# A change to a kernel

A Trainium2 kernel in raw Bass. Each change is traced through the code before it is run; then its result is given, and at the end why.

## The inputs

The reference program's inputs, by name, type and shape:

~~~text
x: float32 [4, 256, 256]
fside_BxS2xS2_0: float32 [4, 256, 256]
ctx_1024: float32 [4, 256, 128]
L0_attn_w_kv_a: float32 [256, 320]
L0_attn_q_a_gamma: float32 [192]
L0_attn_w_qb: float32 [192, 3072]
L0_attn_kv_a_gamma: float32 [64]
L0_attn_w_kvb: float32 [64, 4096]
L0_attn_w_o: float32 [2048, 256]
L0_ffn_router_w: float32 [32, 256]
L0_ffn_e_bias: float32 [32]
L0_ffn_W_gate: float32 [32, 256, 128]
L0_ffn_W_up: float32 [32, 256, 128]
L0_ffn_W_down: float32 [32, 128, 256]
L0_ffn_shared_gate: float32 [256, 256]
L0_ffn_shared_up: float32 [256, 256]
L0_ffn_shared_down: float32 [256, 256]
~~~

## The kernel

This version passes the check below. Parts that the changes do not touch are left out, as marked.

~~~python
from contextlib import ExitStack
import concourse.bass as bass
from concourse import mybir
ALU = mybir.AluOpType
ACT = mybir.ActivationFunctionType
AX = mybir.AxisListType
F32 = mybir.dt.float32
BF16 = mybir.dt.bfloat16
U32 = mybir.dt.uint32
P = 128
B, S, D = 4, 256, 256
NT = B * S // P
NJ = S // P
KD = D // P
NH, DN, DR, DV, QL, KL = 16, 128, 64, 128, 192, 64
DQK = KL + DR
HC = 4
GH = 4
NHU = B * NH
E, TOPK, NG, TKG = 32, 4, 8, 3
# ... lines 21 to 24 left out
XG = 4
NG_E = E // XG
XR = 64
NPAIR = E // 2
# ... lines 29 to 32 left out
FINISH = ("combine", 0), ("mix", 5), ("combine", 1), ("mix", 6), ("combine", 2), ("combine", 3), ("mix", 7), (
# ... lines 34 to 39 stand in the diff
NOSLOT = 4096.0
# ... lines 41 to 47 left out
NLATE = NPAIR + len(MIXED) * P
# ... lines 49 to 55 left out
    ("r_choose", 1), ("r_weights", 2), ("r_pos", 4), ("r_slots", 1)) + tuple((f"scatter{i}", 4) for i in range(NJ * TOPK))
# ... lines 57 to 63 stand in the diff
    ("x_scale", ("s_gate", 0)), ("x_scale", ("s_up", 0)), ("x_scale", ("r_weights", 2)),
# ... lines 65 to 71 left out
SCATTER_AFTER = ("x_qscale", "x_round", "x_qT", "x_mm", "x_smooth2", "x_scale2", "x_back2", "x_qscale2")
# ... lines 73 to 92 stand in the diff
            at += FRONT_NEXT
    units = [(NJ * b + j, c) for b in range(B) for c in range(NH // HC) for j in range(NJ)]
    ahead = 3
    def late(kind, b):
        return ("scatter", b, int(kind[7:])) if kind.startswith("scatter") else (kind, b)
    for b in range(B):
# ... lines 99 to 101 left out
        at = 4 * NH * (b + 1) + Y_AT
# ... lines 103 to 109 left out
        for kind, gap in CROSS_AND_ROUTE:
            at += gap if b < B - 2 else min(gap, 3)
# ... lines 112 to 120 stand in the diff
        for what in ODD_SLOT if hn % 2 else EVEN_SLOT:
# ... lines 122 to 146 left out
    for kind, _ in CROSS_AND_ROUTE:
# ... lines 148 to 169 left out
    steps += [("gather", t) for t in range(NT) if t not in MIXED]
    steps += FINISH
# ... lines 172 to 180 stand in the diff
    "s_gate": [("sg", 1)], "s_up": [("su", 1)], "s_down": [("sd", 1)],
    "xpT": [("xpT", 1)], "gate_up": [("gu", 1)], "hidT": [("hidT", 1)], "down": [("dn", 1)],
    "mix": [("mix", 1)],
}
class Ring:
    def __init__(self, steps):
        self.at = {}
# ... lines 188 to 190 left out
        for step in steps:
# ... lines 192 to 196 left out
            for name, empties in ITEMS.get(step[0], []):
# ... lines 198 to 201 left out
                    n += 1
# ... lines 203 to 210 stand in the diff
    y_dram = nc.dram_tensor("expert_out", (E * XR, D), F32, kind="Internal").ap()
    with ExitStack() as stack:
        def sb(name, shape, dt=F32):
            return stack.enter_context(nc.sbuf_tensor(name, shape, dt))
        def sem(name):
            return stack.enter_context(nc.semaphore(name))
# ... lines 217 to 219 left out
        cst = sb("consts", [P, NCONST])
        id_bf = sb("ident_bf16", [P, P], BF16)
        tri_bf = sb("tri_bf16", [P, P], BF16)
        ones_bf = sb("ones_bf16", [P, P], BF16)
# ... lines 224 to 235 stand in the diff
        reg_b = sb("region_b", [P, 8192])
# ... lines 237 to 248 stand in the diff
        kT = reg_h[:, 1024:2048].rearrange("p (b m) -> p b m", b=B)
        qn0 = reg_h[:, 2048:3072].rearrange("p (t m) -> p t m", t=NT)
        qn1 = reg_h[:, 3072:4096].rearrange("p (t m) -> p t m", t=NT)
# ... lines 252 to 255 left out
        def home(e):
            s = e % NHOME
            if s < SLOTS_A:
                r, o = reg_a, s * WE
            elif s < SLOTS_A + SLOTS_B:
                r, o = reg_b, (s - SLOTS_A) * WE
            else:
                r, o = reg_c, (s - SLOTS_A - SLOTS_B) * WE
            return r[:, o:o + WE]
        def gate_up_of(e):
            return home(e)[:, 0:2 * KD * I].rearrange("p (k m) -> p k m", k=KD)
        def down_of(e):
            return home(e)[:, 2 * KD * I:WE]
        reg_t = sb("region_t", [P, 3072])
        reg_r = sb("region_r", [P, 2048])
        wkva = reg_b[:, 6144:6784].rearrange("p (k n) -> p k n", k=KD)
# ... lines 272 to 276 left out
        hE = reg_r[:, 0:512].rearrange("p (u q) -> p u q", u=2)
# ... lines 278 to 284 stand in the diff
        qa = reg_r[:, 0:1024].rearrange("p (i d) -> p i d", i=4)
        gu = reg_r[:, 1024:2048].rearrange("p (i d) -> p i d", i=4)
        late = reg_r[:, 1024:1024 + NLATE]
        meta = reg_r[:, 1024 + NLATE:1024 + NLATE + 9 * NPAIR].rearrange("p (i m) -> p i m", i=NPAIR)
# ... lines 289 to 295 stand in the diff
        kr = sb("k_rope_tmp", [P, 2, DR])
        qs = sb("q_chunk", [P, 2, HC * DQK])
# ... lines 298 to 302 left out
        mv = sb("mean_var", [P, 3, NT, 2])
# ... lines 304 to 311 stand in the diff
        sm = sb("smooth", [P, B, 36])
        qb = sb("q_bf16", [P, 4, D], BF16)
# ... lines 314 to 316 left out
        h3T = sb("h_moeT", [P, B, KD, S])
# ... lines 318 to 325 left out
        chosen = sb("chosen", [P, NT, E], BF16)
        slotf = sb("slot_f32", [P, 4, NJ * TOPK])
# ... lines 328 to 339 stand in the diff
        bank_emptied = [sem(f"bank_emptied{k}") for k in range(NBANK)]
# ... lines 341 to 347 left out
        sg = {n: sem(n) for n in names}
        scattered = [sem(f"scattered{b}") for b in range(B)]
        y_stored = [sem(f"y_stored{g}") for g in range(NG_E)]
        gathered = [sem(f"gathered{i}") for i in range(8)]
# ... lines 352 to 354 left out
        ident = c_(C_ID, P)
        masks = c_(C_MASK, 2 * P)
        def bank(item):
            return psum[:, ring.at[item][0], :]
        def wait_empty(eng, item):
            k, before, _, _ = ring.at[item]
            if before:
                eng.wait_ge(bank_emptied[k], before)
        def wait_filled(eng, item):
            k, _, filled, _ = ring.at[item]
            eng.wait_ge(bank_filled[k], filled)
        def wait_emptied(eng, item):
            k, _, _, after = ring.at[item]
            eng.wait_ge(bank_emptied[k], after)
        def fills(ins, item):
            ins.then_inc(bank_filled[ring.at[item][0]], 1)
        def empties(ins, item):
            ins.then_inc(bank_emptied[ring.at[item][0]], 1)
        step_no = {}
        for step in steps:
# ... lines 375 to 379 left out
        q_order = [step for step in steps if step[0] == "qT"]
# ... lines 381 to 417 stand in the diff
            for i in range(NZ):
                sp.dma_start(xz[:, n * i:n * (i + 1)], zeros[:, 0:n]).then_inc(sg["xp_zeroed"], 16)
            for p in range(NH // 2):
                wait_emptied(sp, ("prepM", p))
            for e in range(SLOTS_A + 5):
                load_expert(e)
            wait_filled(sp, ("fused", NT - 1))
# ... lines 425 to 432 left out
            wait_emptied(sp, ("h2", B - 1))
            sp.wait_ge(sg["meta_zeroed"], 1)
            sp.dma_start(late, consts[:, NCONST:NCONST + NLATE]).then_inc(ld["late"], 16)
# ... lines 436 to 442 left out
            for side in range(2):
                sp.dma_start(meta[side * XR:side * XR + CAP], slots[side, :, :, W_TOK:]).then_inc(ld["meta"], 16)
# ... lines 445 to 449 left out
            for e in range(NHOME, E):
                if (e - NHOME) % XG == 0:
                    wait_filled(sp, ("dn", (e - NHOME) // XG))
# ... lines 453 to 458 left out
            for i, (_, t) in enumerate(FINISH):
                sp.wait_ge(sg["combined"], i + 1)
                sp.dma_start(ov[:, t, :], xres[:, t, :]).then_inc(sg["out_stored"], 16)
            sp.wait_ge(sg["out_stored"], 16 * NT)
        @block.tensor
        def _(pe):
            def mm(out_, lhsT, rhs, first=True, last=True):
                return nc.tensor.matmul(out_, lhsT, rhs, start=first, stop=last)
# ... lines 467 to 470 left out
            def turn(out_, in_, idn=None):
                return nc.tensor.transpose(out_, in_, ident if idn is None else idn)
            def bf(item):
                return bank(item).bitcast(BF16)
            for step in steps:
                kind, a = step[0], step[1:]
                if kind == "setup":
                    pe.wait_ge(ld["consts"], 16)
                elif kind == "hT":
                    t, = a
                    pe.wait_ge(sg["h_ready"], nth("ln1_stats", t // NJ) + 1)
# ... lines 482 to 485 left out
                elif kind == "fused":
                    t, = a
                    if t == 0:
                        pe.wait_ge(ld["wkva"], 16)
# ... lines 490 to 495 left out
                elif kind == "latT":
                    t, = a
                    pe.wait_ge(sg["lat_ready"], t + 1)
                    wait_empty(pe, step)
# ... lines 500 to 538 stand in the diff
                    wait_empty(pe, step)
                    for i in range(HC):
# ... lines 541 to 545 left out
                elif kind == "scores":
                    hn, = a
                    b, n = hn // NH, hn % NH
                    if n == 0:
                        for j in range(NJ):
                            wait_emptied(pe, ("latT", NJ * b + j))
                    if n % HC == 0:
                        for j in range(NJ):
                            wait_emptied(pe, ("qT", NJ * b + j, n // HC))
# ... lines 555 to 559 left out
                    mm(o[:, P:3 * P], q[:, P:2 * P], kT[:, b, :]).then_inc(sg["scores_ready"], 1)
# ... lines 561 to 586 left out
                elif kind in ("y_first", "y_last"):
# ... lines 588 to 594 left out
                    for i in range(n) if kind == "y_first" else range(n, NH // 2):
                        last = mm(bank(item)[:, 0:D], oT[:, (t // NJ) % 2, i, (t % 2) * P:(t % 2 + 1) * P],
# ... lines 597 to 635 stand in the diff
                    pe.wait_ge(sg["h_ready"], nth("x_stats", b) + 1)
# ... lines 637 to 642 left out
                elif kind == "x_back":
                    b, = a
                    for item, src in ((("xs", b), xsT), (("ws", b), wsT)):
                        if item[0] == "xs":
                            wait_emptied(pe, ("xT", b))
                        else:
                            pe.wait_ge(sg["scaledT_w"], b + 1)
# ... lines 650 to 719 left out
                elif kind == "r_T":
# ... lines 721 to 728 left out
                    fills(last, item)
# ... lines 730 to 736 stand in the diff
                        for k in range(KD):
                            last = mm_halves(bank(item)[:, j * E:(j + 1) * E], h3T[:, b, k, j * P:(j + 1) * P],
                                      rwT[:, k, :], k == 0, k == KD - 1)
                    fills(last, item)
                elif kind == "r_pos":
# ... lines 742 to 751 left out
                    fills(last, item)
                elif kind in ("s_gate", "s_up"):
# ... lines 754 to 760 stand in the diff
                        for k in range(KD):
                            last = mm(bank(item)[:, oh_ * 256:(oh_ + 1) * 256],
                                      shT[:, i, k, oh_ * P:(oh_ + 1) * P], h3T[:, b, k, :], k == 0, k == KD - 1)
                    fills(last, item)
# ... lines 765 to 771 stand in the diff
                        for k in range(2):
                            last = mm(bank(item)[:, j * 256:(j + 1) * 256], act_s[:, b % 2, k, j * P:(j + 1) * P],
                                      shT[:, 2, k, :], k == 0, k == 1)
                    fills(last, item)
                elif kind == "xpT":
# ... lines 777 to 783 left out
                    fills(last, step)
# ... lines 785 to 791 stand in the diff
                        pe.wait_ge(sg["padding_ready"], 1)
# ... lines 793 to 831 left out
        def _(act):
            def copy(out_, in_, scale=1.0):
                return nc.scalar.activation(out_, in_, ACT.Copy, scale=scale)
            for step in steps:
# ... lines 836 to 854 left out
                elif kind == "latT":
                    t, = a
                    wait_filled(act, step)
# ... lines 858 to 869 stand in the diff
                    wait_filled(act, step)
                    if u >= 2:
# ... lines 872 to 878 stand in the diff
                    wait_filled(act, step)
                    C = (NH // HC) * b + c
                    if C >= 2:
                        act.wait_ge(sg["scores_ready"], HC * (C - 1))
# ... lines 883 to 892 left out
                elif kind == "probsT" and a[0] % 2 != PT_DVE:
# ... lines 894 to 897 left out
                    copy(probsT[:, hn % 4, :], ps_pt[:, 0:384]).then_inc(sg["probsT_copied"], 1)
                elif kind == "pv" and a[0] % 2 == 1:
# ... lines 900 to 905 left out
                    if b == 1 and i0 == 0:
# ... lines 907 to 928 stand in the diff
# ... lines 929 to 958 left out
                elif kind == "x_scale2":
# ... lines 960 to 962 left out
                    copy(xsT[:, 0:256], gu[:, 3, :], sm[:, b, 22:23]).then_inc(sg["scaledT_a"], 1)
# ... lines 964 to 1025 left out
        def _(dve):
            v = nc.vector
            chain = [0]
            def link(ins):
                chain[0] += 1
                ins.then_inc(sg["dve_chain"], 1)
                dve.wait_ge(sg["dve_chain"], chain[0])
# ... lines 1033 to 1045 left out
            for step in steps:
# ... lines 1047 to 1050 left out
                elif kind == "ln1_stats":
                    b, = a
                    dve.wait_ge(ld[f"x{b}"], 16)
                    ln_stats(0, b)
                elif kind == "ln1_norm":
# ... lines 1056 to 1060 left out
                    if b == 0:
                        dve.wait_ge(ld["consts"], 16)
                        v.tensor_copy(id_bf[:], ident)
                        v.tensor_copy(tri_bf[:], c_(C_TRI, P)).then_inc(sg["consts_ready"], 1)
# ... lines 1065 to 1078 stand in the diff
                    kp = fused_s[:, QL + KL:QL + KL + DR]
                    o = (t % NJ) * DR
                    v.tensor_tensor(kr[:, 0, :], kp, c_(C_COS + o, DR), ALU.mult)
                    link(v.tensor_tensor(kr[:, 1, :].rearrange("p (two x) -> p two x", two=2)[:, ::-1, :],
# ... lines 1083 to 1101 stand in the diff
                    u = nth(*step)
# ... lines 1103 to 1112 left out
                    v.tensor_tensor(qp, qp,
                                    c_(C_COS + o, DR).rearrange("p (o x) -> p o x", o=1).broadcast_to([P, HC, DR]),
                                    ALU.mult).then_inc(sg["rope_parts"], 1)
# ... lines 1116 to 1141 left out
                elif kind == "y_add":
# ... lines 1143 to 1146 left out
                    if t == NT - 1:
# ... lines 1148 to 1158 stand in the diff
                    b, = a
# ... lines 1160 to 1167 left out
                elif kind == "x_T":
# ... lines 1169 to 1171 left out
                    link(v.tensor_reduce(sm[:, b, 0:2], bank(item).rearrange("p (k t) -> p k t", k=KD), AX.X, ALU.max,
                                         apply_absolute_value=True))
                    v.scalar_tensor_tensor(sm[:, b, 2:4], sm[:, b, 0:2], EPS_Q, rden[:, b, 0:2], ALU.max, ALU.mult
                                           ).then_inc(sg["ratio_ready"], 1)
                elif kind == "x_smooth":
                    b, = a
# ... lines 1178 to 1188 stand in the diff
                    b, = a
                    for i, item in enumerate((("xs", b), ("ws", b))):
                        wait_filled(dve, item)
                        last = v.tensor_reduce(sm[:, b, 10 + 2 * i:12 + 2 * i],
                                               bank(item).rearrange("p (j d) -> p j d", j=2), AX.X, ALU.max,
                                               apply_absolute_value=True)
                    link(last)
                    link(v.tensor_scalar(sm[:, b, 10:14], sm[:, b, 10:14], EPS_Q, 1.0 / QMAX, ALU.max, ALU.mult))
                    v.reciprocal(sm[:, b, 14:18], sm[:, b, 10:14]).then_inc(sg["inv_ready"], 1)
                elif kind == "x_round":
# ... lines 1199 to 1204 left out
                    v.tensor_scalar(qb[:], qa, ROUND, ROUND, ALU.add, ALU.subtract).then_inc(sg["q_ready"], 1)
# ... lines 1206 to 1214 left out
                elif kind == "x_gate":
# ... lines 1216 to 1220 left out
                    v.scalar_tensor_tensor(sm[:, b, 19:20], sm[:, b, 18:19], EPS_Q, rden[:, b, 2:3], ALU.max,
                                           ALU.mult).then_inc(sg["ratio2_ready"], 1)
                elif kind == "x_smooth2":
                    b, = a
                    dve.wait_ge(sg["smooth_root2"], b + 1)
# ... lines 1226 to 1232 stand in the diff
                    item = ("as", b)
                    wait_filled(dve, item)
                    link(v.tensor_reduce(sm[:, b, 23:27], bank(item).rearrange("p (i m) -> p i m", i=4), AX.X, ALU.max,
                                         apply_absolute_value=True))
                    link(v.tensor_scalar(sm[:, b, 23:27], sm[:, b, 23:27], EPS_Q, 1.0 / QMAX, ALU.max, ALU.mult))
                    v.reciprocal(sm[:, b, 27:31], sm[:, b, 23:27]).then_inc(sg["inv2_ready"], 1)
                elif kind == "x_round2":
# ... lines 1240 to 1245 left out
                    v.tensor_scalar(fb, fa, ROUND, ROUND, ALU.add, ALU.subtract).then_inc(sg["q2_ready"], 1)
                elif kind == "x_mm2":
# ... lines 1248 to 1258 left out
                    if b == B - 1:
                        v.memset(meta, 0.0).then_inc(sg["meta_zeroed"], 1)
# ... lines 1261 to 1263 left out
                elif kind == "r_norm":
                    b, = a
                    if b >= 2:
                        dve.wait_ge(scattered[b - 2], 16 * NJ * TOPK)
                        wait_filled(dve, ("h3T", b - 2))
                    ln_normalise(2, b, nth("r_stats", b), lambda j: h3[:, b % 2, j, 0:D])
# ... lines 1270 to 1282 stand in the diff
                    lo = rt[:, 1, 0:2 * n2].rearrange("p (g two) -> p g two", two=2)
# ... lines 1284 to 1381 left out
                    empties(v.scalar_tensor_tensor(es[:, 1, :], es[:, 0, :], 1.0, bank(("sg", b)),
                                                   ALU.add, ALU.mult), ("sg", b))
# ... lines 1384 to 1436 left out
                elif kind == "combine":
# ... lines 1438 to 1441 left out
                    for k in range(TOPK):
                        n = (t % 2) * TOPK + k
                        dve.wait_ge(gathered[n], 16 * (t // 2 + 1))
                        ins = v.scalar_tensor_tensor(xres[:, t, :], gbuf[:, n, :], wtok[:, t, k:k + 1],
# ... lines 1446 to 1450 left out
        def _(pool):
            g = nc.gpsimd
            chain = [0]
            def link(ins):
                chain[0] += 1
                ins.then_inc(sg["pool_chain"], 1)
                pool.wait_ge(sg["pool_chain"], chain[0])
            for step in steps:
# ... lines 1459 to 1513 left out
                elif kind == "gather":
                    t, = a
                    if t == 0:
                        pool.wait_ge(sg["gather_ready"], B)
# ... lines 1518 to 1521 left out
                    for k in range(TOPK):
                        n = (t % 2) * TOPK + k
                        g.indirect_dma_start(
                            out=gbuf[:, n, :], out_offset=None, in_=y_dram,
                            in_offset=bass.IndirectOffsetOnAxis(ap=gath[:, t, k:k + 1], axis=0),
                            bounds_check=E * XR - 1, oob_is_err=False).then_inc(gathered[n], 16)
def shape_constants():
    import numpy as np
    c = np.zeros((P, NCONST + NLATE), np.float32)
    i = np.arange(P)
    c[:, C_ID:C_ID + P] = np.eye(P)
    c[:, C_MASK + P:C_MASK + 2 * P] = np.where(i[None, :] > i[:, None], -1e30, 0.0)
    c[:, C_TRI:C_TRI + P] = i[:, None] < i[None, :]
    freq = (1.0 / np.float32(10000.0) ** (np.arange(0, DR, 2, dtype=np.float32) / np.float32(DR))).astype(np.float32)
    for j in range(NJ):
        angle = (np.arange(P, dtype=np.float32) + np.float32(j * P))[:, None] * freq[None, :]
        cos, sin = np.cos(angle).astype(np.float32), np.sin(angle).astype(np.float32)
        o = j * DR
        c[:, C_COS + o:C_COS + o + DR] = np.concatenate([cos, cos], 1)
        c[:, C_SIN + o:C_SIN + o + DR] = np.concatenate([sin, -sin], 1)
    c[:, C_I32:C_I32 + E] = np.arange(E)
    c[:, C_I8:C_I8 + NG] = np.arange(NG)
    c[:, C_SLOT0:C_SLOT0 + E] = np.arange(E) * CAP
    c[:, C_TOKEN:C_TOKEN + NT] = np.arange(NT)[None, :] * P + i[:, None]
# ... lines 1546 to 1554 stand in the diff
    from concourse import mybir as _mybir
# ... lines 1556 to 1563 stand in the diff
    args.append(nc.dram_tensor("out_0_dram", (B, S, D), F32, kind="ExternalOutput").ap())
# ... lines 1565 to 1567 left out
~~~

## The check

Each version is built for the chip and then run in the instruction-level simulator with its race detector on. The run must end, and the outputs must be finite and agree with the reference within bounds. A version can fail by a data race, a semaphore race, a deadlock, NaN or inf, wrong values, a read of memory that it has not written, or a refusal by the build. The simulator fills memory that was never written with NaN and refuses most reads of bytes that still belong to an earlier tile.

## Change 1, to the kernel above

~~~diff
--- before.py
+++ after.py
@@ -34,6 +34,8 @@
     "combine", 4)
 I = 128
 WE = 2 * KD * I + D
+NVEC = QL + KL + E
+NFOLD = QL + 2 * KL + D
 SM_SCALE = 1.0 / float(DN + DR) ** 0.5
 EPS_LN, EPS_RMS, EPS_Q, QMAX = 1e-5, 1e-6, 1e-6, 127.0
 ROUND = 12582912.0
@@ -57,7 +59,7 @@
 EVEN_SLOT = ("scores", 0, "norm", 1, "q", "probsT", 2, "qT", 3)
 ODD_SLOT = ("norm", "scores", "rope", 0, "probsT", 1, "pv", 2, 3)
 Y_AT, WX_AT, WX_FIRST = 19, 55, 11
-PREP_AT = (5, 12)
+PREP_AT = (4, 0), (5, 3), (6, 10), (7, 13)
 FRONT_AT, FRONT_GAPS, FRONT_NEXT = (6, 36, 50), (0, 2, 5, 8), 4
 FILL = (
     ("x_stats", ("r_groups", 2)), ("x_norm", ("r_best", 2)), ("x_T", ("r_choose", 2)),
@@ -73,20 +75,14 @@
 def plan():
     places = [[] for _ in range(4 * NHU + 200)]
     steps = [("setup",), ("ln1_stats", 0), ("ln1_norm", 0), ("hT", 0), ("hT", 1), ("fused", 0), ("fused", 1),
-             ("prepT", 0), ("latents", 0), ("prepT", 1), ("latents", 1), ("latT", 0), ("prepM", 0),
-             ("prepT", 2), ("latT", 1), ("prepT", 3), ("prepM", 1), ("prepT", 4), ("prepT", 5), ("q", 0, 0),
-             ("rope", 0, 0), ("q", 1, 0), ("prepM", 2), ("rope", 1, 0), ("prepT", 6), ("prepT", 7), ("qT", 0, 0),
-             ("prepM", 3), ("prepT", 8), ("ln1_stats", 1), ("prepT", 9), ("qT", 1, 0), ("q", 0, 1), ("ln1_norm", 1),
-             ("prepM", 4), ("prepT", 10), ("rope", 0, 1), ("prepT", 11)]
-    places[0] += [("prepM", 5)]
-    for p, at in zip((6, 7), PREP_AT):
-        places[at].append(("prepT", 2 * p))
-        places[at + 1].append(("prepT", 2 * p + 1))
-        places[at + 3].append(("prepM", p))
+             ("latents", 0), ("latents", 1), ("prepM", 0), ("latT", 0), ("prepM", 1), ("latT", 1),
+             ("q", 0, 0), ("rope", 0, 0), ("q", 1, 0), ("rope", 1, 0), ("prepM", 2), ("prepM", 3),
+             ("qT", 0, 0), ("qT", 1, 0), ("q", 0, 1), ("rope", 0, 1)]
+    for p, at in PREP_AT:
+        places[at].append(("prepM", p))
     for b, at in zip((1, 2, 3), FRONT_AT):
-        if b > 1:
-            places[at - 4].append(("ln1_stats", b))
-            places[at - 2].append(("ln1_norm", b))
+        places[at - 4].append(("ln1_stats", b))
+        places[at - 2].append(("ln1_norm", b))
         for t in (2 * b, 2 * b + 1):
             for kind, gap in zip(("hT", "fused", "latents", "latT"), FRONT_GAPS):
                 places[at + gap].append((kind, t))
@@ -112,9 +108,6 @@
             if b == B - 2 and kind.startswith("scatter"):
                 break
             places[at].append(late(kind, b))
-    places[4 * 5 + 1].append(("rwT",))
-    for i in range(3):
-        places[4 * (6 + i) + 1].append(("shT", i))
     steps += [("attention",)]
     for hn in range(NHU):
         u = hn // 2 + ahead
@@ -172,9 +165,8 @@
     return steps
 ITEMS = {
     "hT": [("hT", 1)], "fused": [("fused", 1)], "latT": [("latT", 1)],
-    "prepT": [("prepT", 1)], "prepM": [("prepM", 1)],
+    "prepM": [("prepM", 1)],
     "q": [("q", 1)], "qT": [("qT", 1)], "y_first": [("y", 1)],
-    "wx": [("fsT", 1), ("cxT", 1)], "rwT": [("rwT", 1)], "shT": [("shT", 1)],
     "x_T": [("xT", 1)], "x_back": [("xs", 1), ("ws", 1)], "x_qT": [("xqT", 1), ("xb", 1)],
     "x_mm": [("h1", 1)], "x_back2": [("as", 1)], "x_qT2": [("aqT", 1), ("wb", 1)], "x_mm2": [("h2", 1)],
     "r_T": [("h3T", 1)], "r_logit": [("logit", 1)], "r_pos": [("pos", 1)],
@@ -203,8 +195,7 @@
                 self.at[(name,) + step[1:]] = (k, emptied[k], filled[k] + 1, emptied[k] + empties)
                 filled[k] += 1
                 emptied[k] += empties
-def decoder_layer(nc, x, fside, ctx_w, w_kv_a, q_gamma, w_qb, kv_gamma, w_kvb, w_o, router_w, e_bias,
-                  w_gate, w_up, w_down, sh_gate, sh_up, sh_down, consts, out):
+def decoder_layer(nc, x, w_kv_a, vectors, fold, rope0, rope1, fside_t, ctx_t, router_t, shared_t, experts, consts, out):
     steps = plan()
     ring = Ring(steps)
     xp_dram = nc.dram_tensor("expert_rows", (SLOTS, XW), F32, kind="Internal").ap()
@@ -224,12 +215,11 @@
         xres = sb("x_residual", [P, NT, D])
         neg_half = sb("neg_half", [P, 1])
         pos_half = sb("pos_half", [P, 1])
-        gam_q = sb("gamma_q", [P, QL])
-        gam_kv = sb("gamma_kv", [P, KL])
-        bias_e = sb("e_bias", [P, E])
+        vec = sb("vectors", [P, NVEC])
+        gam_q, gam_kv, bias_e = vec[:, 0:QL], vec[:, QL:QL + KL], vec[:, QL + KL:]
         w_mo = sb("w_folded_out", [P, NH // 2, D])
-        fs = sb("fside", [P, B, 2, D])
-        cx = sb("ctx", [P, B, 2, I])
+        fsT = sb("fsideT", [P, B, 512])
+        cxT = sb("ctxT", [P, B, 256])
         rwT = sb("router_wT", [P, KD, E])
         shT = sb("shared_wT", [P, 3, KD, D])
         reg_a = sb("region_a", [P, 6912])
@@ -237,12 +227,12 @@
         reg_c = sb("region_c", [P, 4096])
         reg_g = sb("region_g", [P, 4096])
         reg_h = sb("region_h", [P, 4096])
-        wq0 = reg_a[:, 0:NH * DN].rearrange("p (h m) -> p h m", h=NH)
-        wkq = reg_a[:, 2048:6144].rearrange("p (h m) -> p h m", h=NH)
-        wo = reg_b[:, 0:4096].rearrange("p (h d) -> p h d", h=NH)
+        def folded(h):
+            c, o = h // HC, (h % HC) * NFOLD
+            return reg_b[:, o:o + NFOLD] if c == NH // HC - 1 else reg_a[:, c * HC * NFOLD + o:c * HC * NFOLD + o + NFOLD]
         qT = reg_b[:, 4096:6144].rearrange("p (c h t) -> p c h t", c=2, h=HC)
-        wf0 = reg_c[:, 0:2048].rearrange("p (h m) -> p h m", h=NH)
-        wf1 = reg_c[:, 2048:4096].rearrange("p (h m) -> p h m", h=NH)
+        wf0 = reg_c[:, 0:2048].rearrange("p (c m) -> p c m", c=NH // HC)
+        wf1 = reg_c[:, 2048:4096].rearrange("p (c m) -> p c m", c=NH // HC)
         oT = reg_g[:, :].rearrange("p (b i t) -> p b i t", b=2, i=NH // 2)
         xpT = reg_g[:, 0:KD * (SLOTS + XR - CAP)].rearrange("p (k s) -> p k s", k=KD)
         kv = reg_h[:, 0:1024].rearrange("p (t m) -> p t m", t=NT)
@@ -278,7 +268,6 @@
         hET = reg_r[:, 512:1024].rearrange("p (u q) -> p u q", u=2)
         hn_f = reg_r[:, 0:512].rearrange("p (j d) -> p j d", j=NJ)
         hT_f = reg_r[:, 512:1024].rearrange("p (i m) -> p i m", i=2)
-        wT = reg_g[:, 2048:3328].rearrange("p (i m) -> p i m", i=4)
         fused_s = reg_r[:, 1024:1344]
         sq = reg_r[:, 1408:1664]
         qn = reg_r[:, 1664:1664 + 2 * QL].rearrange("p (i m) -> p i m", i=2)
@@ -289,7 +278,6 @@
         wsel = reg_r[:, 1600:1600 + 5 * NPAIR].rearrange("p (m i) -> p m i", m=5)
         onehot = reg_b[:, 2048:8192].rearrange("p (i t) -> p i t", i=NPAIR)
         zeros = reg_g[:, 3584:4096]
-        rw = reg_g[:, 3328:3584]
         ssq = sb("sum_squares", [P, NT, 2])
         rrms = sb("rrms", [P, NT, 2])
         weps = sb("rms_eps", [P, NT, 2])
@@ -304,8 +292,6 @@
         rstd = sb("rstd", [P, 3, NT])
         vtmp = sb("var_eps", [P, 3, NT])
         h2 = sb("h_cross", [P, NJ, D])
-        fsT = sb("fsideT", [P, 512])
-        cxT = sb("ctxT", [P, 256])
         xsT = sb("x_scaledT", [P, 512])
         wsT = sb("w_scaledT", [P, 512])
         rden = sb("rden", [P, B, 3])
@@ -328,12 +314,10 @@
         scat = sb("slot_scatter", [P, NT, TOPK], U32)
         gath = sb("slot_gather", [P, NT, TOPK], U32)
         wtok = sb("token_weights", [P, NT, TOPK])
-        h3T_flat = h3T[:].rearrange("p b k t -> p (b k t)")
-        shw = h3T_flat[:, 0:1536].rearrange("p (i o d) -> p i o d", i=3, o=2)
         gbuf = reg_b[:, 0:2048].rearrange("p (n d) -> p n d", n=8)
-        ld = {k: sem("ld_" + k) for k in ("consts", "x0", "x1", "x2", "x3", "wkva", "gam", "fs", "cx", "rw", "sh", "bias", "late", "meta")}
-        ld_fold = [sem(f"ld_fold{i}") for i in range(2)]
-        ld_rope_cols = [sem(f"ld_rope_cols{i}") for i in range(2)]
+        ld = {k: sem("ld_" + k) for k in ("consts", "x0", "x1", "x2", "x3", "wkva", "vec", "fs", "cx", "rw", "sh", "late", "meta")}
+        ld_fold = [sem(f"ld_fold{c}") for c in range(NH // HC)]
+        ld_rope_cols = sem("ld_rope_cols")
         ld_experts = [sem(f"ld_experts{g}") for g in range(E // XG)]
         ld_rows = [sem(f"ld_rows{i}") for i in range(NS // 2)]
         bank_filled = [sem(f"bank_filled{k}") for k in range(NBANK)]
@@ -381,37 +365,28 @@
         @block.sync
         def _(sp):
             def load_expert(e):
-                s = ld_experts[e // XG]
-                w = gate_up_of(e)
-                sp.dma_start(w[:, :, 0:I], w_gate[e].rearrange("(k p) i -> p k i", p=P)).then_inc(s, 16)
-                sp.dma_start(w[:, :, I:], w_up[e].rearrange("(k p) i -> p k i", p=P)).then_inc(s, 16)
-                sp.dma_start(down_of(e), w_down[e]).then_inc(s, 16)
-            xt = x.rearrange("b (j p) d -> b p j d", p=P)
-            sp.dma_start(xres[:, 0:2, :], xt[0]).then_inc(ld["x0"], 16)
+                sp.dma_start(home(e), experts[:, e]).then_inc(ld_experts[e // XG], 16)
+            def load_fold(c):
+                n = HC * NFOLD
+                dst = reg_b[:, 0:n] if c == NH // HC - 1 else reg_a[:, c * n:(c + 1) * n]
+                sp.dma_start(dst, fold[:, c]).then_inc(ld_fold[c], 16)
+            sp.dma_start(xres[:, 0:2, :], x[:, 0:2]).then_inc(ld["x0"], 16)
             sp.dma_start(cst[:], consts[:, 0:NCONST]).then_inc(ld["consts"], 16)
-            sp.dma_start(wkva[:], w_kv_a.rearrange("(k p) n -> p k n", p=P)).then_inc(ld["wkva"], 16)
-            sp.dma_start(gam_q[:], q_gamma.partition_broadcast(P)).then_inc(ld["gam"], 16)
-            sp.dma_start(gam_kv[:], kv_gamma.partition_broadcast(P)).then_inc(ld["gam"], 16)
-            wqh = w_qb.rearrange("p (h m) -> p h m", h=NH)
-            kvh = w_kvb.rearrange("p (h m) -> p h m", h=NH)
-            woh = w_o.rearrange("(h p) d -> p h d", p=P)
-            for i in range(2):
-                hs = slice(i * NH // 2, (i + 1) * NH // 2)
-                sp.dma_start(wkq[0:KL, hs], kvh[:, hs]).then_inc(ld_fold[i], 16)
-                sp.dma_start(wq0[:, hs], wqh[0:P, hs, 0:DN]).then_inc(ld_fold[i], 16)
-                sp.dma_start(wkq[KL:P, hs, 0:DN], wqh[P:QL, hs, 0:DN]).then_inc(ld_fold[i], 16)
-                sp.dma_start(wo[:, hs], woh[:, hs]).then_inc(ld_fold[i], 16)
-                sp.dma_start(wf0[:, hs, KL:], wqh[0:P, hs, DN:]).then_inc(ld_rope_cols[i], 16)
-                sp.dma_start(wf1[0:KL, hs, KL:], wqh[P:QL, hs, DN:]).then_inc(ld_rope_cols[i], 16)
-            sp.dma_start(xres[:, 2:4, :], xt[1]).then_inc(ld["x1"], 16)
-            sp.dma_start(xres[:, 4:6, :], xt[2]).then_inc(ld["x2"], 16)
-            sp.dma_start(xres[:, 6:8, :], xt[3]).then_inc(ld["x3"], 16)
-            sp.dma_start(fs[:], fside.rearrange("b (o p) d -> p b o d", p=P)).then_inc(ld["fs"], 16)
-            sp.dma_start(cx[:], ctx_w.rearrange("b (o p) i -> p b o i", p=P)).then_inc(ld["cx"], 16)
-            sp.dma_start(rw[0:E, :], router_w).then_inc(ld["rw"], 16)
-            sp.dma_start(bias_e[:], e_bias.partition_broadcast(P)).then_inc(ld["bias"], 16)
-            for i, w in enumerate((sh_gate, sh_up, sh_down)):
-                sp.dma_start(shw[:, i], w.rearrange("(o p) d -> p o d", p=P)).then_inc(ld["sh"], 16)
+            sp.dma_start(wkva, w_kv_a).then_inc(ld["wkva"], 16)
+            sp.dma_start(vec[:], vectors).then_inc(ld["vec"], 16)
+            load_fold(0)
+            sp.dma_start(wf0[:, :, HC * KL:], rope0).then_inc(ld_rope_cols, 16)
+            sp.dma_start(wf1[0:KL, :, HC * KL:], rope1).then_inc(ld_rope_cols, 16)
+            load_fold(1)
+            sp.dma_start(xres[:, 2:4, :], x[:, 2:4]).then_inc(ld["x1"], 16)
+            load_fold(2)
+            load_fold(3)
+            sp.dma_start(xres[:, 4:6, :], x[:, 4:6]).then_inc(ld["x2"], 16)
+            sp.dma_start(xres[:, 6:8, :], x[:, 6:8]).then_inc(ld["x3"], 16)
+            sp.dma_start(fsT[:], fside_t).then_inc(ld["fs"], 16)
+            sp.dma_start(cxT[:], ctx_t).then_inc(ld["cx"], 16)
+            sp.dma_start(rwT[:], router_t).then_inc(ld["rw"], 16)
+            sp.dma_start(shT[:], shared_t).then_inc(ld["sh"], 16)
             sp.wait_ge(sg["zeros_ready"], 1)
             xz = xp_dram.rearrange("(p a) d -> p (a d)", p=P)
             n = SLOTS * XW // P // NZ
@@ -500,39 +475,31 @@
                     turn(bank(step)[:, 0:P], qn[:, t % 2, 0:P])
                     turn(bank(step)[:, P:2 * P], kv[:, t, :])
                     fills(turn(bank(step)[0:64, 2 * P:3 * P], qn[:, t % 2, P:QL]), step)
-                elif kind == "prepT":
-                    h, = a
-                    if h % (NH // 2) == 0:
-                        pe.wait_ge(ld_fold[h // (NH // 2)], 16 * 4)
-                    wait_empty(pe, step)
-                    turn(bank(step)[:, 0:P], wq0[:, h, :])
-                    turn(bank(step)[:, P:2 * P], wkq[:, h, 0:DN])
-                    fills(turn(bank(step)[:, 256:320], wkq[0:KL, h, DN:], ident[0:KL, 0:KL]), step)
                 elif kind == "prepM":
                     p, = a
-                    wait_emptied(pe, ("prepT", 2 * p))
-                    wait_emptied(pe, ("prepT", 2 * p + 1))
+                    pe.wait_ge(ld_fold[2 * p // HC], 16)
                     wait_empty(pe, step)
                     for i in range(2):
-                        w = wT[:, (2 * p + i) % 4, :]
-                        wkT = w[:, P:P + KL]
+                        w = folded(2 * p + i)
+                        wkT = w[:, QL:QL + KL]
                         mm_halves(bank(step)[:, i * KL:(i + 1) * KL], w[:, 0:P], wkT)
-                        mm(bank(step)[0:64, 128 + i * KL:128 + (i + 1) * KL], w[:, P + KL:2 * P], wkT)
+                        mm(bank(step)[0:64, 128 + i * KL:128 + (i + 1) * KL], w[:, P:QL], wkT)
                     for i in range(2):
-                        last = mm(bank(step)[i * KL:(i + 1) * KL, 256:512], wT[:, (2 * p + i) % 4, 256:320], wo[:, 2 * p + i, :])
+                        w = folded(2 * p + i)
+                        last = mm(bank(step)[i * KL:(i + 1) * KL, 256:512], w[:, QL + KL:QL + 2 * KL], w[:, QL + 2 * KL:])
                     fills(last, step)
                 elif kind == "q":
                     t, c = a
                     if t < NJ:
                         for p in range(HC * c // 2, HC * (c + 1) // 2):
                             wait_emptied(pe, ("prepM", p))
-                        pe.wait_ge(ld_rope_cols[HC * c // (NH // 2)], 32)
+                        pe.wait_ge(ld_rope_cols, 32)
                     if nth(*step) == 0:
                         pe.wait_ge(sg["tail_rows_zero"], 2)
                     wait_emptied(pe, ("latT", t))
                     wait_empty(pe, step)
-                    mm(bank(step), qn0[:, t, :], wf0[:, HC * c:HC * (c + 1), :], True, False)
-                    fills(mm(bank(step), qn1[:, t, :], wf1[:, HC * c:HC * (c + 1), :], False, True), step)
+                    mm(bank(step), qn0[:, t, :], wf0[:, c, :], True, False)
+                    fills(mm(bank(step), qn1[:, t, :], wf1[:, c, :], False, True), step)
                 elif kind == "qT":
                     u = nth(*step)
                     pe.wait_ge(sg["rope_added"], u + 1)
@@ -597,39 +564,6 @@
                                   w_mo[:, i, :], i == 0, i == NH // 2 - 1)
                     if kind == "y_last":
                         fills(last, item)
-                elif kind == "wx":
-                    b, = a
-                    item = ("fsT", b)
-                    if b == 0:
-                        pe.wait_ge(ld["fs"], 16)
-                        pe.wait_ge(ld["cx"], 16)
-                    wait_empty(pe, item)
-                    for k in range(KD):
-                        for o in range(2):
-                            last = turn(bank(item)[:, k * 256 + o * P:k * 256 + (o + 1) * P],
-                                        fs[:, b, o, k * P:(k + 1) * P])
-                    fills(last, item)
-                    item = ("cxT", b)
-                    wait_empty(pe, item)
-                    for o in range(2):
-                        last = turn(bank(item)[:, o * P:(o + 1) * P], cx[:, b, o, :])
-                    fills(last, item)
-                elif kind == "rwT":
-                    pe.wait_ge(ld["rw"], 16)
-                    wait_empty(pe, step)
-                    for k in range(KD):
-                        last = turn(bank(step)[:, k * E:(k + 1) * E], rw[0:E, k * P:(k + 1) * P], ident[0:E, 0:E])
-                    fills(last, step)
-                elif kind == "shT":
-                    i, = a
-                    if i == 0:
-                        pe.wait_ge(ld["sh"], 48)
-                    wait_empty(pe, step)
-                    for k in range(KD):
-                        for o in range(2):
-                            last = turn(bank(step)[:, k * 256 + o * P:k * 256 + (o + 1) * P],
-                                        shw[:, i, o, k * P:(k + 1) * P])
-                    fills(last, step)
                 elif kind == "x_T":
                     b, = a
                     item = ("xT", b)
@@ -730,7 +664,8 @@
                 elif kind == "r_logit":
                     b, = a
                     item = ("logit", b)
-                    wait_emptied(pe, ("rwT",))
+                    if b == 0:
+                        pe.wait_ge(ld["rw"], 16)
                     wait_emptied(pe, ("h3T", b))
                     wait_empty(pe, item)
                     for j in range(NJ):
@@ -754,7 +689,8 @@
                     b, = a
                     i = ("s_gate", "s_up").index(kind)
                     item = (("sg", "su")[i], b)
-                    wait_emptied(pe, ("shT", i))
+                    if b == 0:
+                        pe.wait_ge(ld["sh"], 16)
                     wait_emptied(pe, ("h3T", b))
                     wait_empty(pe, item)
                     for oh_ in range(2):
@@ -765,7 +701,6 @@
                 elif kind == "s_down":
                     b, = a
                     item = ("sd", b)
-                    wait_emptied(pe, ("shT", 2))
                     wait_emptied(pe, ("su", b))
                     wait_empty(pe, item)
                     for j in range(NJ):
@@ -785,7 +720,7 @@
                 elif kind == "gate_up":
                     g, = a
                     item = ("gu", g)
-                    pe.wait_ge(ld_experts[g], 16 * 3 * XG)
+                    pe.wait_ge(ld_experts[g], 16 * XG)
                     for i in range((g * XG * CAP) // 256, min(-(-((g + 1) * XG * CAP + XR - CAP) // 256), NS // 2)):
                         wait_emptied(pe, ("xpT", i))
                     if g == 0:
@@ -858,12 +793,6 @@
                     copy(qn0[:, t, :], bank(step)[:, 0:P])
                     copy(kT[:, t // 2, (t % 2) * P:(t % 2 + 1) * P], bank(step)[:, P:2 * P])
                     empties(copy(qn1[0:KL, t, :], bank(step)[0:64, 2 * P:3 * P]), step)
-                elif kind == "prepT" and a[0] % 2 == 0:
-                    h, = a
-                    wait_filled(act, step)
-                    if h >= 4:
-                        wait_filled(act, ("prepM", h // 2 - 2))
-                    empties(copy(wT[:, h % 4, :], bank(step)[:, 0:320]), step)
                 elif kind == "q":
                     t, c = a
                     u = nth(*step)
@@ -872,7 +801,8 @@
                         wait_filled(act, q_order[u - 2])
                     if u >= 2:
                         act.wait_ge(sg["rope_added"], u - 1)
-                    empties(copy(qs[:, u % 2], bank(step), SM_SCALE), step)
+                    empties(copy(qs[:, u % 2].rearrange("p (h two x) -> p two h x", h=HC, two=2),
+                                 bank(step).rearrange("p (two h x) -> p two h x", two=2, h=HC), SM_SCALE), step)
                 elif kind == "qT":
                     t, c = a
                     b = t // NJ
@@ -907,22 +837,6 @@
                         act.wait_ge(sg["xp_zeroed"], 16 * NZ)
                     copy(oT[:, b % 2, i0:i0 + 2, :].rearrange("p i t -> p (i t)"), ps_o
                          ).then_inc(sg["heads_copied"], 1)
-                elif kind == "wx":
-                    b, = a
-                    if b >= 1:
-                        act.wait_ge(sg["scaledT_w"], b)
-                        act.wait_ge(sg["scaledT_c"], b)
-                    wait_filled(act, ("fsT", b))
-                    empties(copy(fsT[:], bank(("fsT", b))), ("fsT", b))
-                    wait_filled(act, ("cxT", b))
-                    empties(copy(cxT[:], bank(("cxT", b))[:, 0:256]), ("cxT", b))
-                elif kind == "rwT":
-                    wait_filled(act, step)
-                    empties(copy(rwT[:].rearrange("p k e -> p (k e)"), bank(step)[:, 0:KD * E]), step)
-                elif kind == "shT":
-                    i, = a
-                    wait_filled(act, step)
-                    empties(copy(shT[:, i].rearrange("p k d -> p (k d)"), bank(step)), step)
                 elif kind == "x_scale":
                     b, = a
                     act.wait_ge(sg["smooth_ready"], b + 1)
@@ -1065,14 +979,14 @@
                 elif kind == "latents":
                     t, = a
                     if t == 0:
-                        dve.wait_ge(ld["gam"], 32)
+                        dve.wait_ge(ld["vec"], 16)
                     dve.wait_ge(sg["rms_ready"], t + 1)
                     wait_emptied(dve, ("fused", t))
                     if t >= 2:
                         wait_filled(dve, ("latT", t - 2))
-                    v.scalar_tensor_tensor(qn[:, t % 2, :], fused_s[:, 0:QL], rrms[:, t, 0:1], gam_q[:],
+                    v.scalar_tensor_tensor(qn[:, t % 2, :], fused_s[:, 0:QL], rrms[:, t, 0:1], gam_q,
                                            ALU.mult, ALU.mult)
-                    v.scalar_tensor_tensor(kv[:, t, 0:KL], fused_s[:, QL:QL + KL], rrms[:, t, 1:2], gam_kv[:],
+                    v.scalar_tensor_tensor(kv[:, t, 0:KL], fused_s[:, QL:QL + KL], rrms[:, t, 1:2], gam_kv,
                                            ALU.mult, ALU.mult)
                     if t >= 1:
                         dve.wait_ge(sg["lat_ready"], t)
@@ -1083,19 +997,13 @@
                                          kp.rearrange("p (two x) -> p two x", two=2),
                                          c_(C_SIN + o, DR).rearrange("p (two x) -> p two x", two=2), ALU.mult))
                     v.tensor_tensor(kv[:, t, KL:], kr[:, 0, :], kr[:, 1, :], ALU.add).then_inc(sg["lat_ready"], 1)
-                elif kind == "prepT" and a[0] % 2 == 1:
-                    h, = a
-                    wait_filled(dve, step)
-                    if h >= 4:
-                        wait_filled(dve, ("prepM", h // 2 - 2))
-                    empties(v.tensor_copy(wT[:, h % 4, :], bank(step)[:, 0:320]), step)
                 elif kind == "prepM":
                     p, = a
                     wait_filled(dve, step)
                     pb = bank(step)
-                    v.tensor_copy(wf0[:, 2 * p:2 * p + 2, 0:KL], pb[:, 0:128].rearrange("p (h m) -> p h m", h=2))
-                    v.tensor_copy(wf1[0:KL, 2 * p:2 * p + 2, 0:KL],
-                                  pb[0:64, 128:256].rearrange("p (h m) -> p h m", h=2))
+                    o = (p % 2) * 2 * KL
+                    v.tensor_copy(wf0[:, p // 2, o:o + 2 * KL], pb[:, 0:128])
+                    v.tensor_copy(wf1[0:KL, p // 2, o:o + 2 * KL], pb[0:64, 128:256])
                     empties(v.tensor_copy(w_mo[:, p, :], pb[:, 256:512]), step)
                 elif kind == "rope":
                     t, c = a
@@ -1148,11 +1056,12 @@
                         v.memset(xpT[:, :, SLOTS:], 0.0).then_inc(sg["padding_ready"], 1)
                 elif kind == "wx":
                     b, = a
-                    wait_emptied(dve, ("fsT", b))
-                    v.tensor_reduce(rden[:, b, 0:2], fsT[:].rearrange("p (k o) -> p k o", k=KD), AX.X, ALU.max,
+                    if b == 0:
+                        dve.wait_ge(ld["fs"], 16)
+                        dve.wait_ge(ld["cx"], 16)
+                    v.tensor_reduce(rden[:, b, 0:2], fsT[:, b].rearrange("p (k o) -> p k o", k=KD), AX.X, ALU.max,
                                     apply_absolute_value=True)
-                    wait_emptied(dve, ("cxT", b))
-                    link(v.tensor_reduce(rden[:, b, 2:3], cxT[:], AX.X, ALU.max, apply_absolute_value=True))
+                    link(v.tensor_reduce(rden[:, b, 2:3], cxT[:, b], AX.X, ALU.max, apply_absolute_value=True))
                     link(v.tensor_scalar(rden[:, b, :], rden[:, b, :], EPS_Q, None, ALU.max))
                     link(v.reciprocal(rden[:, b, :], rden[:, b, :]))
                 elif kind == "x_stats":
@@ -1178,11 +1087,10 @@
                     dve.wait_ge(sg["smooth_root"], b + 1)
                     link(v.tensor_scalar(sm[:, b, 6:8], sm[:, b, 4:6], EPS_Q, None, ALU.max))
                     v.reciprocal(sm[:, b, 8:10], sm[:, b, 6:8]).then_inc(sg["smooth_ready"], 1)
-                    wait_emptied(dve, ("fsT", b))
                     if b >= 1:
                         wait_filled(dve, ("as", b - 1))
                     for k in range(KD):
-                        last = v.tensor_scalar(wsT[:, k * 256:(k + 1) * 256], fsT[:, k * 256:(k + 1) * 256],
+                        last = v.tensor_scalar(wsT[:, k * 256:(k + 1) * 256], fsT[:, b, k * 256:(k + 1) * 256],
                                                sm[:, b, 6 + k:7 + k], None, ALU.mult)
                     last.then_inc(sg["scaledT_w"], 1)
                 elif kind == "x_back":
@@ -1226,7 +1134,7 @@
                     link(v.tensor_scalar(sm[:, b, 21:22], sm[:, b, 20:21], EPS_Q, None, ALU.max))
                     v.reciprocal(sm[:, b, 22:23], sm[:, b, 21:22]).then_inc(sg["smooth_ready2"], 1)
                     wait_filled(dve, ("ws", b))
-                    v.tensor_scalar(wsT[:, 0:256], cxT[:], sm[:, b, 21:22], None, ALU.mult
+                    v.tensor_scalar(wsT[:, 0:256], cxT[:, b], sm[:, b, 21:22], None, ALU.mult
                                     ).then_inc(sg["scaledT_c"], 1)
                 elif kind == "x_back2":
                     b, = a
@@ -1270,13 +1178,11 @@
                 elif kind == "r_groups":
                     b, = a
                     wait_emptied(dve, ("logit", b))
-                    if b == 0:
-                        dve.wait_ge(ld["bias"], 16)
                     link(v.tensor_scalar(sc[:, 0, :], sc[:, 0, :], 1.0, None, ALU.add))
                     link(v.reciprocal(sc[:, 1, :], sc[:, 0, :]))
                     link(v.tensor_tensor(
                         sc[:, 2, :].rearrange("p (j e) -> p j e", j=NJ), sc[:, 1, :].rearrange("p (j e) -> p j e", j=NJ),
-                        bias_e[:].rearrange("p (o e) -> p o e", o=1).broadcast_to([P, NJ, E]), ALU.add))
+                        bias_e.rearrange("p (o e) -> p o e", o=1).broadcast_to([P, NJ, E]), ALU.add))
                     n2 = NJ * NG
                     quad = sc[:, 2, :].rearrange("p (g two x) -> p g two x", two=2, x=2)
                     hi = rt[:, 0, 0:2 * n2].rearrange("p (g two) -> p g two", two=2)
@@ -1546,9 +1452,34 @@
     c[:, C_EXPERT:C_EXPERT + NPAIR] = 2 * np.arange(NPAIR)[None, :] + i[:, None] // XR
     c[:, C_MIXED:] = np.concatenate([np.arange(t * P, (t + 1) * P) for t in MIXED])
     return c
-_INS = ['x', 'fside_BxS2xS2_0', 'ctx_1024', 'L0_attn_w_kv_a', 'L0_attn_q_a_gamma', 'L0_attn_w_qb',
-        'L0_attn_kv_a_gamma', 'L0_attn_w_kvb', 'L0_attn_w_o', 'L0_ffn_router_w', 'L0_ffn_e_bias', 'L0_ffn_W_gate',
-        'L0_ffn_W_up', 'L0_ffn_W_down', 'L0_ffn_shared_gate', 'L0_ffn_shared_up', 'L0_ffn_shared_down']
+def laid_out(inputs):
+    import numpy as np
+    f = {n: np.asarray(a) for n, a in inputs.items()}
+    wqb = f["L0_attn_w_qb"].reshape(QL, NH, DN + DR)
+    wkvb = f["L0_attn_w_kvb"].reshape(KL, NH, 2 * DN)
+    wo = f["L0_attn_w_o"].reshape(NH, P, D)
+    fold = np.concatenate([wqb[:, :, 0:DN].transpose(2, 1, 0), wkvb[:, :, 0:DN].transpose(2, 1, 0),
+                           wkvb[:, :, DN:].transpose(2, 1, 0), wo.transpose(1, 0, 2)], 2)
+    tiled = lambda a, k: a.reshape((k, P) + a.shape[1:]).swapaxes(0, 1)
+    gate, up, down = (f["L0_ffn_W_" + n] for n in ("gate", "up", "down"))
+    gate_up = np.concatenate([gate, up], 2).reshape(E, KD, P, 2 * I).transpose(2, 0, 1, 3).reshape(P, E, 2 * KD * I)
+    shared = [tiled(f["L0_ffn_shared_" + n].T, KD) for n in ("gate", "up", "down")]
+    vectors = np.concatenate([f["L0_attn_q_a_gamma"], f["L0_attn_kv_a_gamma"], f["L0_ffn_e_bias"]])
+    given = {
+        "x": tiled(f["x"].reshape(B * S, D), NT),
+        "w_kv_a": tiled(f["L0_attn_w_kv_a"], KD),
+        "vectors": np.broadcast_to(vectors[None], (P, NVEC)),
+        "fold": fold.reshape(P, NH // HC, HC * NFOLD),
+        "rope0": wqb[0:P, :, DN:].reshape(P, NH // HC, HC * DR),
+        "rope1": wqb[P:, :, DN:].reshape(KL, NH // HC, HC * DR),
+        "fside_t": f["fside_BxS2xS2_0"].reshape(B, D, KD, P).transpose(3, 0, 2, 1).reshape(P, B, 2 * D),
+        "ctx_t": f["ctx_1024"].transpose(2, 0, 1),
+        "router_t": tiled(f["L0_ffn_router_w"].T, KD),
+        "shared_t": np.stack(shared, 1),
+        "experts": np.concatenate([gate_up, down.transpose(1, 0, 2)], 2),
+        "consts": shape_constants(),
+    }
+    return {n: np.ascontiguousarray(a) for n, a in given.items()}
 def kernel(**inputs):
     import numpy as _np
     import concourse.bacc as _bacc
@@ -1556,8 +1487,7 @@
     from concourse.bass_utils import run_bass_kernel_spmd as _run
     nc = _bacc.Bacc("TRN2", target_bir_lowering=False, num_devices=1)
     arrays, args = {}, []
-    given = {name: _np.ascontiguousarray(inputs[name]) for name in _INS}
-    given["shape_constants"] = shape_constants()
+    given = laid_out(inputs)
     for name, a in given.items():
         arrays[f"in_{name}_dram"] = a
         args.append(nc.dram_tensor(f"in_{name}_dram", a.shape, _mybir.dt.from_np(a.dtype), kind="ExternalInput").ap())
~~~

### Trace

1. Inventory of the diff.
- Constants: NVEC = 192+64+32 = 288 and NFOLD = 192+128+256 = 576.
- `plan()`: `prepT`, `rwT` and `shT` steps go; `prepM` 4..7 go to places 0, 3, 10, 13; `ln1_stats`/`ln1_norm` of b=1 move to places 2 and 4.
- `ITEMS` loses prepT, fsT, cxT, rwT, shT.
- Signature: 12 host-laid inputs plus out.
- SBUF: `vec`, `fsT` [P,B,512], `cxT` [P,B,256]; `fs`, `cx`, `wT`, `rw` and `shw` go; `folded(h)` in reg_a/reg_b; `wf0`/`wf1` viewed as (c m).
- Semaphores: gam and bias become vec; `ld_fold` has four; `ld_rope_cols` one; experts counted 16 each.
- PE, ACT and DVE: prepM, q, wx, x_smooth, x_smooth2, r_logit, r_groups, s_gate/up, s_down, gate_up and latents are altered.
- Host: `laid_out` and `kernel`.

2. Do the folded weights fit and stay disjoint? One chunk is HC*NFOLD = 4*576 = 2304. Chunks 0, 1, 2 fill reg_a 0:2304, 2304:4608, 4608:6912, exactly its width. Chunk 3 takes reg_b 0:2304. `qT` is reg_b 4096:6144 and `wkva` 6144:6784. `folded(0)` is reg_a 0:576, `folded(7)` is reg_a 4032:4608, `folded(15)` is reg_b 1728:2304. Each agrees with `load_fold(c)`, so no neighbour is touched.

3. When may an expert overwrite them? WE = 768, so nine experts fill reg_a and five more reg_b 0:3840. SP runs `wait_emptied(sp, ("prepM", p))` for all eight p first. DVE empties prepM only after `wait_filled`, attached to the last matmul of the pair; the Trainium skill's TensorE page says matmuls complete in program order, so every read of `folded` has ended by then. That wait closes the overwrite.

4. Does the host layout of `fold` match the matmuls? `wqb[:, :, 0:DN].transpose(2,1,0)` is [128 dn, 16, 192 ql], then wk^T [128,16,64], wv^T [128,16,64], wo [128,16,256]: 576 columns. Formerly wT[:,0:128] was wq rows 0..127 transposed, 128:192 wk^T, 192:256 wq rows 128..191, 256:320 wv^T. Now `w[:, 0:P]`, `w[:, QL:QL+KL]`, `w[:, P:QL]`, `w[:, QL+KL:QL+2*KL]` are those same four, and `w[:, QL+2*KL:]` is 256 columns of wo. Output shapes stay [128,64], [64,64] and [64,256]. Same products.

5. PE waits in prepM: `ld_fold[2*p//HC]` gives 0,0,1,1,2,2,3,3 for p = 0..7. Each semaphore receives a single DMA of 16, and 16 is awaited, the full increment the DMA page asks for. The removed `wait_emptied` on prepT protected wT, which has no remaining printed use.

6. Is the new wf layout carried through to `qs`? p=0 writes `wf0[:, 0, 0:128]` for heads 0,1; p=1 writes 128:256; p=7 writes chunk 3, 128:256. Rope columns sit at 256:512, from rope0 (P,4,256), whose order is head then x. Bank columns therefore read (two h x) with two=2, h=4, x=64. The ACT copy reads that and writes `qs` as (h two x): output strides 64, 128, 1 over [2,4,64], at most three free dimensions. PSUM is only read, so no narrow-write rule applies. Head h again holds its 64 latent then its 64 rope values, which rope and qT expect. The reordering is consistent on both sides.

7. Are all parts of wf present before q? q(t<2,c) waits for prepM 2c and 2c+1 emptied and for `ld_rope_cols` 32, the total of its two DMAs. wf1 rows 64..127 need the zeros behind `tail_rows_zero` 2, still awaited at the first q. Their memset lies in left-out lines; the partition range 64+ does not meet the new writes to `[0:KL]`.

8. Could the moved prepM steps come too late in the order? Units run (0,0),(1,0),(0,1),(1,1),(0,2),(1,2),(0,3). With ahead=3, hn=0 issues (1,1), hn=2 issues (0,2), hn=6 issues (0,3). prepM 4 and 5 are at places 0 and 3, within hn=0; prepM 6 is at place 10 (hn=2) and 7 at 13 (hn=3). In the prelude, prepM 0,1 precede q(0,0) and prepM 2,3 precede q(0,1). Each q's requirement is earlier in the shared step order, so no cycle arises here.

9. ACT on q(0,1), u=2: it needs qT(0,0) filled and rope_added ≥ 1. The prelude has rope(0,0) and qT(0,0) before q(0,1). For u=3 at hn=0, qT(1,0) is also in the prelude. No wait points forward.

10. The front of b=1: stats at 2, norm at 4, hT(2) at 6, latents(2) at 11, latT(2) at 14, latT(3) at 18. The first q of batch 1 is u=8, hn=10, place about 40. The prelude now puts latents 1 before latT 0; they use qn[:,1] against qn[:,0], and `kr` is guarded by `lat_ready`. The bank arithmetic is rebuilt from `plan()` by `Ring`; its rule and the attention bank handoff are in left-out lines.

11. fsT and cxT: the old transpose gave fsT[p,k,o] = fside[b,o,128k+p]; `reshape(B,D,KD,P).transpose(3,0,2,1)` gives the same, and ctx.transpose(2,0,1) gives [i,b,o]. DVE waits on ld fs and cx at wx(0). x_smooth and x_smooth2 run on the same engine afterwards, and one DMA covers every batch. The per-batch `scaledT_w`/`scaledT_c` waits on ACT guarded a buffer that was rewritten; it is now written once. Does the unlinked first reduce in wx leave a stale rden? The linked second reduce follows it on the strict FIFO of VectorE, and its completion is awaited before the tensor_scalar.

12. Router: `tiled(router.T, KD)` gives [p,k,e], with ld rw awaited at r_logit(0). Shared: w.T tiled gives [p,k,o], stacked on axis 1 to (P,3,2,256), with ld sh awaited at s_gate/s_up(0). s_down has no load wait of its own, but it waits for `su` of b emptied, which needs s_up to have filled, after ld sh. That covers `shT[:, 2]`.

13. Experts: concat(gate,up) reshaped to [P,E,2,256] flattens to 512, then down at 512:768, matching `gate_up_of` and `down_of`. A group has four DMAs of 16 = 64 = `16 * XG`. x tiled by 8 gives token block t = 2b+j, matching `xres`. vectors: 0:192, 192:256, 256:288, awaited at 16 by DVE in latents(0); `bias_e` is read later on the same engine. Names and positions of the twelve inputs match the signature in order.

14. Space: fs and cx (12 KiB) and the small fsT/cxT (3 KiB) give way to 12 KiB, a drop of 3 KiB. Semaphores: 14+2+2 = 18 before, 13+4+1 = 18 now. Neither budget grows.

15. Weighing. No printed line yields a fault. The riskiest new access is the expert load over the folded weights in reg_a and reg_b 0:2304, closed by SP's wait for every prepM emptied; next is the permuted q copy, closed by the identical (two h x) order of rope0 and of prepM's columns. The remaining risk is the unseen bank handoff at the attention step with a shorter prelude. The forecast is a pass.

Verdict before the run: it passes the check (chance of passing: 87 in 100).

### Result

The version passed the check. It also gave the right result on a Trainium2 chip.

## Why change 1 passed

A near version deadlocked:

~~~text
DeadlockException: Deadlock detected!
simulate(): machine quiescent with 14 timeline(s) still parked — deadlock:
  Core 0: PE is stuck at I-1942 (EventSemaphore, just before kernel.py:441): ld_experts0 (Sem118) is 64 and must be >= 192. Everything found on this core that adds to it has run; SP I-91 (DMACopy, kernel.py:368) is the last in program order.
  Core 0: SP is stuck at I-130 (DMACopy, kernel.py:368): bank_filled3 (Sem134) is 6 and must be >= 7. PE I-1994 (Matmult, kernel.py:441) would add 1, but comes 44 instructions after I-1
~~~

From that version to this one:

~~~diff
--- before.py
+++ after.py
@@ -721,5 +721,5 @@
                     g, = a
                     item = ("gu", g)
-                    pe.wait_ge(ld_experts[g], 16 * 3 * XG)
+                    pe.wait_ge(ld_experts[g], 16 * XG)
                     for i in range((g * XG * CAP) // 256, min(-(-((g + 1) * XG * CAP + XR - CAP) // 256), NS // 2)):
                         wait_emptied(pe, ("xpT", i))
~~~

The place most easily broken is the count on `ld_experts`. `load_expert` used to issue three DMAs per expert, for gate, up and down. It now issues one: `sp.dma_start(home(e), experts[:, e]).then_inc(ld_experts[e // XG], 16)`. A group of XG = 4 experts therefore adds 4 * 16 = 64, and `pe.wait_ge(ld_experts[g], 16 * XG)` asks for exactly 64.

The near version kept `16 * 3 * XG` = 192. Its message says "ld_experts0 (Sem118) is 64 and must be >= 192" and that everything found that adds to it has run, so PE stops there for ever. SP is parked as a consequence: it needs bank_filled3 at 7, and the matmul that would add it, PE I-1994, comes later on PE than the stuck I-1942. That SP wait is likely the one before the reload of an expert's slot, `wait_filled(sp, ("dn", (e - NHOME) // XG))`.

The deciding rule comes from the code and the message: a wait can be met only if the increments that reach its semaphore add up to its threshold. The DMA page adds that only the full 16 of a DMA means all its data has landed, so 64 also covers all four loads.

The trace in hindsight. The forecast was right. Step 13 decided it: "A group has four DMAs of 16 = 64 = `16 * XG`", the very line in which the near version differs.

Step 10 has one false word: "The prelude now puts latents 1 before latT 0". The old prelude already had `("latents", 0), ("prepT", 1), ("latents", 1), ("latT", 0)`, so that order is not new.

Steps 7 and 10 left the zeroing of the tail rows and the bank handoff at the attention step to left-out lines. The passing run settles both for the simulator, and the chip run gave the right result.

To carry over. When a change merges several DMAs on one semaphore into one, recount increments per group against every wait on that semaphore, here 4 * 16 = 64 against `16 * XG`.
